# Reworked waits for handing attention output to the softmax-division stage, and a later slot for the reciprocal

A Trainium2 kernel in raw Bass, reviewed for correctness before it was run.

## The reference

~~~python
import numpy as np
import jax
import jax.numpy as jnp
def _softmax(x, axis=-1):
    return jax.nn.softmax(x, axis=axis)
def _gelu(x):
    return jax.nn.gelu(x, approximate=True)
def _silu(x):
    return jax.nn.silu(x)
def _sigmoid(x):
    return jax.nn.sigmoid(x)
def _layernorm(x, axis=-1, eps=1e-05):
    m = jnp.mean(x, axis=axis, keepdims=True)
    v = jnp.var(x, axis=axis, keepdims=True)
    return (x - m) / jnp.sqrt(v + eps)
def _scatter_add(tgt, idx, src, axis=0):
    return tgt.at[idx].add(src)
def _segment_sum(src, seg, n):
    return jax.ops.segment_sum(src, seg, n)
kernel_name = 'mk_sandwich_d2_jaxref_r8_7757eb'
def setup_inputs(seed: int=0):
    np.random.seed(seed)
    _w = jnp.asarray
    def _L0_attn_setup():
        import jax, jax.numpy as jnp
        import numpy as np
        B, S, D = (1, 256, 512)
        H = 32
        Q_RANK, KV_RANK = (192, 64)
        NOPE, ROPE, VD = (128, 64, 128)
        QD = NOPE + ROPE
        EPS = 1e-06
        THETA = 10000.0
        def _rmsnorm(x, w):
            return x * jax.lax.rsqrt(jnp.mean(x * x, axis=-1, keepdims=True) + EPS) * w
        def _rotate_half(x):
            h = x.shape[-1] // 2
            return jnp.concatenate([-x[..., h:], x[..., :h]], axis=-1)
        def _apply_rope(x, cos, sin):
            xp = jnp.concatenate([x[..., 0::2], x[..., 1::2]], axis=-1)
            return xp * cos + _rotate_half(xp) * sin
        def _mla_forward(hidden_states, Wq_a, q_a_ln_w, Wq_b, Wkv_a, kv_a_ln_w, Wkv_b, Wo):
            b, s, _ = hidden_states.shape
            q = _rmsnorm(hidden_states @ Wq_a, q_a_ln_w) @ Wq_b
            q = q.reshape(b, s, H, QD).transpose(0, 2, 1, 3)
            q_nope, q_pe = (q[..., :NOPE], q[..., NOPE:])
            ckv = hidden_states @ Wkv_a
            compressed, k_pe = (ckv[..., :KV_RANK], ckv[..., KV_RANK:])
            kv = _rmsnorm(compressed, kv_a_ln_w) @ Wkv_b
            kv = kv.reshape(b, s, H, NOPE + VD).transpose(0, 2, 1, 3)
            k_nope, v = (kv[..., :NOPE], kv[..., NOPE:])
            k_pe = k_pe[:, None, :, :]
            inv_freq = 1.0 / THETA ** (jnp.arange(0, ROPE, 2, dtype=jnp.float32) / ROPE)
            freqs = jnp.outer(jnp.arange(s, dtype=jnp.float32), inv_freq)
            emb = jnp.concatenate([freqs, freqs], axis=-1)
            cos = jnp.cos(emb)[None, None].astype(hidden_states.dtype)
            sin = jnp.sin(emb)[None, None].astype(hidden_states.dtype)
            q_pe = _apply_rope(q_pe, cos, sin)
            k_pe = _apply_rope(k_pe, cos, sin)
            qf = jnp.concatenate([q_nope, q_pe], axis=-1)
            kf = jnp.concatenate([k_nope, jnp.broadcast_to(k_pe, (b, H, s, ROPE))], axis=-1)
            scale = QD ** (-0.5)
            scores = jnp.einsum('bhqd,bhkd->bhqk', qf, kf) * scale
            causal = jnp.tril(jnp.ones((s, s), dtype=bool))
            scores = jnp.where(causal, scores, jnp.finfo(scores.dtype).min)
            probs = jax.nn.softmax(scores, axis=-1)
            o = jnp.einsum('bhqk,bhkd->bhqd', probs, v)
            o = o.transpose(0, 2, 1, 3).reshape(b, s, H * VD)
            return o @ Wo
        key = jax.random.key(seed)
        ks = jax.random.split(key, 8)
        std = 0.02
        return {'hidden_states': jax.random.normal(ks[0], (B, S, D), jnp.float32), 'Wq_a': jax.random.normal(ks[1], (D, Q_RANK), jnp.float32) * std, 'q_a_ln_w': jnp.ones((Q_RANK,), jnp.float32), 'Wq_b': jax.random.normal(ks[2], (Q_RANK, H * QD), jnp.float32) * std, 'Wkv_a': jax.random.normal(ks[3], (D, KV_RANK + ROPE), jnp.float32) * std, 'kv_a_ln_w': jnp.ones((KV_RANK,), jnp.float32), 'Wkv_b': jax.random.normal(ks[4], (KV_RANK, H * (NOPE + VD)), jnp.float32) * std, 'Wo': jax.random.normal(ks[5], (H * VD, D), jnp.float32) * std}
    _L0_attn_in = _L0_attn_setup()
    def _L0_ffn_setup():
        import jax, jax.numpy as jnp
        import numpy as np
        B, S, H, I, R = (4, 32, 512, 1792, 4)
        def _anemll_linear(x, w, su, sv):
            w_eff = w * (su @ sv)
            return jnp.einsum('bsh,oh->bso', x, w_eff)
        key = jax.random.key(seed)
        ks = jax.random.split(key, 10)
        sd = 0.02
        return {'x': jax.random.normal(ks[0], (B, S, H), dtype=jnp.float32), 'gate_w': jax.random.normal(ks[1], (I, H), dtype=jnp.float32) * sd, 'gate_su': jax.random.normal(ks[2], (I, R), dtype=jnp.float32) * 0.5, 'gate_sv': jax.random.normal(ks[3], (R, H), dtype=jnp.float32) * 0.5, 'up_w': jax.random.normal(ks[4], (I, H), dtype=jnp.float32) * sd, 'up_su': jax.random.normal(ks[5], (I, R), dtype=jnp.float32) * 0.5, 'up_sv': jax.random.normal(ks[6], (R, H), dtype=jnp.float32) * 0.5, 'down_w': jax.random.normal(ks[7], (H, I), dtype=jnp.float32) * sd, 'down_su': jax.random.normal(ks[8], (H, R), dtype=jnp.float32) * 0.5, 'down_sv': jax.random.normal(ks[9], (R, I), dtype=jnp.float32) * 0.5}
    _L0_ffn_in = _L0_ffn_setup()
    def _L1_attn_setup():
        import jax, jax.numpy as jnp
        import numpy as np
        HEADS = 32
        key = jax.random.key(seed)
        ks = jax.random.split(key, 5)
        H = 512
        B, S = (2, 256)
        w_scale = 1.0 / np.sqrt(H)
        return {'x': jax.random.normal(ks[0], (B, S, H), dtype=jnp.float32), 'attn_qkvw': jax.random.normal(ks[1], (H, 3 * H), dtype=jnp.float32) * w_scale, 'attn_qkvb': jax.random.normal(ks[2], (3 * H,), dtype=jnp.float32) * 0.02, 'attn_ow': jax.random.normal(ks[3], (H, H), dtype=jnp.float32) * w_scale, 'attn_ob': jax.random.normal(ks[4], (H,), dtype=jnp.float32) * 0.02}
    _L1_attn_in = _L1_attn_setup()
    def _L1_ffn_setup():
        import jax, jax.numpy as jnp
        import numpy as np
        GROUP_SIZE = 32
        def dequantize(qweight, scales, zeros, dtype):
            out_f, in_f = qweight.shape
            w = qweight.astype(dtype).reshape(-1, GROUP_SIZE)
            w = (w - zeros) * scales
            return w.reshape(out_f, in_f)
        key = jax.random.key(seed)
        k1, k2, k3, k4, k5 = jax.random.split(key, 5)
        B, S, IN, OUT = (4, 256, 512, 512)
        n_groups = OUT * IN // GROUP_SIZE
        x = jax.random.normal(k1, (B, S, IN), dtype=jnp.float32)
        qweight = jax.random.randint(k2, (OUT, IN), 0, 32, dtype=jnp.int32)
        scales = jax.random.uniform(k3, (n_groups, 1), dtype=jnp.float32) * 0.01 + 0.0001
        zeros = jax.random.randint(k4, (n_groups, 1), 0, 32).astype(jnp.float32)
        bias = jax.random.normal(k5, (OUT,), dtype=jnp.float32) * 0.02
        return {'x': x, 'qweight': qweight, 'scales': scales, 'zeros': zeros, 'bias': bias}
    _L1_ffn_in = _L1_ffn_setup()
    _d = {'L0_attn_hidden_states': _L0_attn_in['hidden_states'], 'L0_attn_Wq_a': _L0_attn_in['Wq_a'], 'L0_attn_q_a_ln_w': _L0_attn_in['q_a_ln_w'], 'L0_attn_Wq_b': _L0_attn_in['Wq_b'], 'L0_attn_Wkv_a': _L0_attn_in['Wkv_a'], 'L0_attn_kv_a_ln_w': _L0_attn_in['kv_a_ln_w'], 'L0_attn_Wkv_b': _L0_attn_in['Wkv_b'], 'L0_attn_Wo': _L0_attn_in['Wo'], 'L0_ffn_gate_w': _L0_ffn_in['gate_w'], 'L0_ffn_gate_su': _L0_ffn_in['gate_su'], 'L0_ffn_gate_sv': _L0_ffn_in['gate_sv'], 'L0_ffn_up_w': _L0_ffn_in['up_w'], 'L0_ffn_up_su': _L0_ffn_in['up_su'], 'L0_ffn_up_sv': _L0_ffn_in['up_sv'], 'L0_ffn_down_w': _L0_ffn_in['down_w'], 'L0_ffn_down_su': _L0_ffn_in['down_su'], 'L0_ffn_down_sv': _L0_ffn_in['down_sv'], 'L1_attn_attn_qkvw': _L1_attn_in['attn_qkvw'], 'L1_attn_attn_qkvb': _L1_attn_in['attn_qkvb'], 'L1_attn_attn_ow': _L1_attn_in['attn_ow'], 'L1_attn_attn_ob': _L1_attn_in['attn_ob'], 'L1_ffn_qweight': _L1_ffn_in['qweight'], 'L1_ffn_scales': _L1_ffn_in['scales'], 'L1_ffn_zeros': _L1_ffn_in['zeros'], 'L1_ffn_bias': _L1_ffn_in['bias']}
    _x0 = _d['L0_attn_hidden_states']
    _d['L0_attn_hidden_states'] = jax.random.normal(jax.random.fold_in(jax.random.key(seed), 1), (1, 1024, 512), dtype=_x0.dtype)
    del _x0
    return _d
def reference(L0_attn_hidden_states, L0_attn_Wq_a, L0_attn_q_a_ln_w, L0_attn_Wq_b, L0_attn_Wkv_a, L0_attn_kv_a_ln_w, L0_attn_Wkv_b, L0_attn_Wo, L0_ffn_gate_w, L0_ffn_gate_su, L0_ffn_gate_sv, L0_ffn_up_w, L0_ffn_up_su, L0_ffn_up_sv, L0_ffn_down_w, L0_ffn_down_su, L0_ffn_down_sv, L1_attn_attn_qkvw, L1_attn_attn_qkvb, L1_attn_attn_ow, L1_attn_attn_ob, L1_ffn_qweight, L1_ffn_scales, L1_ffn_zeros, L1_ffn_bias):
    def _L0_attn_ref(hidden_states, Wq_a, q_a_ln_w, Wq_b, Wkv_a, kv_a_ln_w, Wkv_b, Wo):
        import jax, jax.numpy as jnp
        import numpy as np
        B, S, D = (1, 256, 512)
        H = 32
        Q_RANK, KV_RANK = (192, 64)
        NOPE, ROPE, VD = (128, 64, 128)
        QD = NOPE + ROPE
        EPS = 1e-06
        THETA = 10000.0
        def _rmsnorm(x, w):
            return x * jax.lax.rsqrt(jnp.mean(x * x, axis=-1, keepdims=True) + EPS) * w
        def _rotate_half(x):
            h = x.shape[-1] // 2
            return jnp.concatenate([-x[..., h:], x[..., :h]], axis=-1)
        def _apply_rope(x, cos, sin):
            xp = jnp.concatenate([x[..., 0::2], x[..., 1::2]], axis=-1)
            return xp * cos + _rotate_half(xp) * sin
        def _mla_forward(hidden_states, Wq_a, q_a_ln_w, Wq_b, Wkv_a, kv_a_ln_w, Wkv_b, Wo):
            b, s, _ = hidden_states.shape
            q = _rmsnorm(hidden_states @ Wq_a, q_a_ln_w) @ Wq_b
            q = q.reshape(b, s, H, QD).transpose(0, 2, 1, 3)
            q_nope, q_pe = (q[..., :NOPE], q[..., NOPE:])
            ckv = hidden_states @ Wkv_a
            compressed, k_pe = (ckv[..., :KV_RANK], ckv[..., KV_RANK:])
            kv = _rmsnorm(compressed, kv_a_ln_w) @ Wkv_b
            kv = kv.reshape(b, s, H, NOPE + VD).transpose(0, 2, 1, 3)
            k_nope, v = (kv[..., :NOPE], kv[..., NOPE:])
            k_pe = k_pe[:, None, :, :]
            inv_freq = 1.0 / THETA ** (jnp.arange(0, ROPE, 2, dtype=jnp.float32) / ROPE)
            freqs = jnp.outer(jnp.arange(s, dtype=jnp.float32), inv_freq)
            emb = jnp.concatenate([freqs, freqs], axis=-1)
            cos = jnp.cos(emb)[None, None].astype(hidden_states.dtype)
            sin = jnp.sin(emb)[None, None].astype(hidden_states.dtype)
            q_pe = _apply_rope(q_pe, cos, sin)
            k_pe = _apply_rope(k_pe, cos, sin)
            qf = jnp.concatenate([q_nope, q_pe], axis=-1)
            kf = jnp.concatenate([k_nope, jnp.broadcast_to(k_pe, (b, H, s, ROPE))], axis=-1)
            scale = QD ** (-0.5)
            scores = jnp.einsum('bhqd,bhkd->bhqk', qf, kf) * scale
            causal = jnp.tril(jnp.ones((s, s), dtype=bool))
            scores = jnp.where(causal, scores, jnp.finfo(scores.dtype).min)
            probs = jax.nn.softmax(scores, axis=-1)
            o = jnp.einsum('bhqk,bhkd->bhqd', probs, v)
            o = o.transpose(0, 2, 1, 3).reshape(b, s, H * VD)
            return o @ Wo
        return _mla_forward(hidden_states, Wq_a, q_a_ln_w, Wq_b, Wkv_a, kv_a_ln_w, Wkv_b, Wo)
    def _L0_ffn_ref(x, gate_w, gate_su, gate_sv, up_w, up_su, up_sv, down_w, down_su, down_sv):
        import jax, jax.numpy as jnp
        import numpy as np
        B, S, H, I, R = (4, 32, 512, 1792, 4)
        def _anemll_linear(x, w, su, sv):
            w_eff = w * (su @ sv)
            return jnp.einsum('bsh,oh->bso', x, w_eff)
        a = _anemll_linear(x, gate_w, gate_su, gate_sv)
        b = _anemll_linear(x, up_w, up_su, up_sv)
        d = jax.nn.silu(a) * b
        return _anemll_linear(d, down_w, down_su, down_sv)
    def _L1_attn_ref(x, attn_qkvw, attn_qkvb, attn_ow, attn_ob):
        import jax, jax.numpy as jnp
        import numpy as np
        HEADS = 32
        B, S, H = x.shape
        hd = H // HEADS
        scale = 1.0 / np.sqrt(hd)
        qkv = x @ attn_qkvw + attn_qkvb
        qkv = qkv.reshape(B, S, 3, HEADS, hd)
        q = jnp.transpose(qkv[:, :, 0], (0, 2, 1, 3))
        k = jnp.transpose(qkv[:, :, 1], (0, 2, 1, 3))
        v = jnp.transpose(qkv[:, :, 2], (0, 2, 1, 3))
        scores = jnp.einsum('bhqd,bhkd->bhqk', q, k) * scale
        probs = jax.nn.softmax(scores, axis=-1)
        ctx = jnp.einsum('bhqk,bhkd->bhqd', probs, v)
        ctx = jnp.transpose(ctx, (0, 2, 1, 3)).reshape(B, S, H)
        return ctx @ attn_ow + attn_ob
    def _L1_ffn_ref(x, qweight, scales, zeros, bias):
        import jax, jax.numpy as jnp
        import numpy as np
        GROUP_SIZE = 32
        def dequantize(qweight, scales, zeros, dtype):
            out_f, in_f = qweight.shape
            w = qweight.astype(dtype).reshape(-1, GROUP_SIZE)
            w = (w - zeros) * scales
            return w.reshape(out_f, in_f)
        w = dequantize(qweight, scales, zeros, x.dtype)
        return jnp.einsum('bsi,oi->bso', x, w) + bias
    x = L0_attn_hidden_states
    x = x + _layernorm(_L0_attn_ref(_layernorm(x, axis=-1), L0_attn_Wq_a, L0_attn_q_a_ln_w, L0_attn_Wq_b, L0_attn_Wkv_a, L0_attn_kv_a_ln_w, L0_attn_Wkv_b, L0_attn_Wo), axis=-1)
    x = x + _layernorm(_L0_ffn_ref(_layernorm(x, axis=-1), L0_ffn_gate_w, L0_ffn_gate_su, L0_ffn_gate_sv, L0_ffn_up_w, L0_ffn_up_su, L0_ffn_up_sv, L0_ffn_down_w, L0_ffn_down_su, L0_ffn_down_sv), axis=-1)
    x = x + _layernorm(_L1_attn_ref(_layernorm(x, axis=-1), L1_attn_attn_qkvw, L1_attn_attn_qkvb, L1_attn_attn_ow, L1_attn_attn_ob), axis=-1)
    x = x + _layernorm(_L1_ffn_ref(_layernorm(x, axis=-1), L1_ffn_qweight, L1_ffn_scales, L1_ffn_zeros, L1_ffn_bias), axis=-1)
    return x
_drawn_inputs = setup_inputs
def setup_inputs(seed=0):
    import zlib
    import numpy as np
    out = dict(_drawn_inputs(seed))
    spreads = {'L0_attn_q_a_ln_w': (1.0, 0.6), 'L0_attn_kv_a_ln_w': (1.0, 0.2)}
    factors = {'L1_ffn_bias': 8.0}
    for name, (base, spread) in spreads.items():
        noise = np.random.default_rng([zlib.crc32(name.encode()), seed]).standard_normal(out[name].shape)
        drawn = base * np.exp(spread * noise) if base else spread * noise
        out[name] = jnp.asarray(drawn.astype(out[name].dtype))
    for name, factor in factors.items():
        out[name] = (out[name] * factor).astype(out[name].dtype)
    return out
~~~

## The kernel before

This version passed the check below.

Parts that the change does not touch are left out, as marked.

~~~python
import concourse.bass as bass
from concourse import mybir
from contextlib import ExitStack
F32 = mybir.dt.float32
F32R = mybir.dt.float32r
BF16 = mybir.dt.bfloat16
I32 = mybir.dt.int32
ALU = mybir.AluOpType
ACT = mybir.ActivationFunctionType
AX = mybir.AxisListType
P = 128
S = 1024
D = 512
NT = S // P
ND = D // P
BANK = 512
NHALF = S // BANK
LN_EPS = 1e-5
H = 32
QR, CR = 192, 64
NOPE, ROPE, VD = 128, 64, 128
PAIRS = H // 2
RMS_EPS = 1e-6
MLA_SCALE = float((NOPE + ROPE) ** -0.5)
PACK = 2 * (2 * P + CR + CR + D)
INNER = 1792
NI = INNER // P
RANK = 4
RIGHT = 2 * INNER + D
SIDES = RIGHT + 2 * D + INNER
HD = 16
GROUPS = H // 4
MHA_SCALE = float(HD ** -0.5)
QGROUP = 32
# ... lines 35 to 38 left out
class Semaphores:
    def __init__(self, nc, name):
        self.nc, self.name, self.taken = nc, name, []
    def __call__(self, name):
        self.taken.append(self.nc.alloc_semaphore(name=f"{self.name}_{name}"))
# ... lines 44 to 47 left out
def norm_block(nc, name, x, hT, ident, project=None, out_dram=None, x_dram=None, scalar_work=None, vector_work=None,
               sync_work=None, projected=None, sync_first=None, sync_each=None, pool_work=None):
    with ExitStack() as ctx:
        sem = lambda n: ctx.enter_context(nc.semaphore(f"{name}_{n}"))
        sb = lambda n, s, d=F32: ctx.enter_context(nc.sbuf_tensor(f"{name}_{n}", s, d))
# ... lines 53 to 64 left out
        py = [ctx.enter_context(nc.psum_tensor(f"{name}_py{i}", [P, D], F32)) for i in range(2)]
        pt = [ctx.enter_context(nc.psum_tensor(f"{name}_pt{i}", [P, ND, P], F32)) for i in range(2)]
# ... lines 67 to 201 left out
def front(nc, io, ident, m, x, h, pe_scratch, rows_scratch):
    sem = Semaphores(nc, "fr")
    with ExitStack() as ctx:
        sb = lambda n, s, d=F32: ctx.enter_context(nc.sbuf_tensor(f"fr_{n}", s, d))
        NCH = H * ROPE // BANK
        HPC = BANK // ROPE
        NROT = NT * NCH
        BATCH = 2
        NB = NT // BATCH
        HN = 4
        WCUT = 8
# ... lines 213 to 229 left out
        ps = [ctx.enter_context(nc.psum_tensor(f"fr_ps{i}", [P, BANK], F32)) for i in range(8)]
# ... lines 231 to 504 left out
def mla_heads(nc, io, ident, m, h, pe_scratch, r_scratch, a_scratch):
    sem = Semaphores(nc, "mh")
    with ExitStack() as ctx:
        sb = lambda n, s, d=F32: ctx.enter_context(nc.sbuf_tensor(f"mh_{n}", s, d))
# ... lines 509 to 526 left out
        score_ps = [ctx.enter_context(nc.psum_tensor(f"mh_score{i}", [P, S], F32)) for i in range(2)]
        turn_ps = [ctx.enter_context(nc.psum_tensor(f"mh_turn{i}", [P, 4, P], F32)) for i in range(2)]
        mix_ps = ctx.enter_context(nc.psum_tensor("mh_mix", [P, BANK], F32))
        prep_ps = ctx.enter_context(nc.psum_tensor("mh_prep", [P, BANK], F32))
# ... lines 531 to 536 left out
        turns_ready, dve_turned, act_turned = sem("turns_ready"), sem("dve_turned"), sem("act_turned")
        inverse_ready, row_out, spread_in = sem("inverse_ready"), sem("row_out"), sem("spread_in")
        mix_ready, mix_taken, mixed_out, a_loaded = sem("mix_ready"), sem("mix_taken"), sem("mixed_out"), m["a_loaded"]
        block = ctx.enter_context(nc.Block())
        SLOTS = 2 * NT
        LAST = PAIRS - 1
        TAIL = slice(0, QR - P)
# ... lines 544 to 613 left out
        def _(pe):
# ... lines 615 to 636 left out
            def prep_rows(i, half):
                pe.wait_ge(prep_used, row_no(i, half))
                pe.wait_ge(inverse_ready, 2 * i + half + 1)
                nc.tensor.transpose(prep_ps[0:8, 0:P], inverse[:, half, :], ident[:]).then_inc(prep_ready, 1)
            def scores(i, s):
# ... lines 642 to 799 left out
        def _(dve):
# ... lines 801 to 836 left out
            def invert(i, half):
                dve.wait_ge(probs_ready, SLOTS * i + 8 * (half + 1))
                if i:
                    dve.wait_ge(prep_ready, row_no(i - 1, half) + 1)
                nc.vector.reciprocal(inverse[:, half, :], sums[:, i % 2, half, :]).then_inc(inverse_ready, 1)
            def take_mix(i, half):
                n = 2 * i + half
# ... lines 844 to 901 left out
def mla_output(nc, io, ident, m, h, sides, w_in, work, a_scratch, x_dram_out):
    with ExitStack() as ctx:
        sem = lambda n: ctx.enter_context(nc.semaphore(f"mo_{n}"))
        sb = lambda n, s, d=F32: ctx.enter_context(nc.sbuf_tensor(f"mo_{n}", s, d))
        w_hi, w_lo, a_in, a_loaded = m["w_hi"], m["w_lo"], m["a_in"], m["a_loaded"]
        x = sb("x", [P, NT, D])
        LEFT, DOWN = 4 * RIGHT // P, 4 * (SIDES - RIGHT) // P
# ... lines 909 to 953 left out
def ffn_inner(nc, io, h, sides, w_in, work, d, down_hi, down_lo):
    with ExitStack() as ctx:
        sem = lambda s: ctx.enter_context(nc.semaphore(f"ff_{s}"))
        sb = lambda n, s, dt=F32: ctx.enter_context(nc.sbuf_tensor(f"ff_{n}", s, dt))
# ... lines 958 to 964 left out
        scale_ps = ctx.enter_context(nc.psum_tensor("ff_scale", [P, 3 * D], F32))
        gate_ps = [ctx.enter_context(nc.psum_tensor(f"ff_gate{i}", [P, BANK], F32)) for i in range(2)]
        up_ps = [ctx.enter_context(nc.psum_tensor(f"ff_up{i}", [P, BANK], F32)) for i in range(2)]
# ... lines 968 to 977 left out
        def _(pe):
# ... lines 979 to 987 left out
            def products(it):
                pe.wait_ge(split, it + 1)
                for half in range(NHALF):
                    wait(pe, d_ready, 2 * it + half - 1)
                    for n, (out, ready) in enumerate(((gate_ps, gate_ready), (up_ps, up_ready))):
                        for k in range(ND):
                            cols = slice(n * D + k * P, n * D + (k + 1) * P)
                            for m, (weights, h) in enumerate(((w_hi, hT_hi), (w_hi, hT_lo), (w_lo, hT_hi))):
                                final = nc.tensor.matmul(out[half][:], weights[:, it % 2, cols], h[:, k, half_of(half)],
                                                         start=k == 0 and m == 0, stop=k == ND - 1 and m == 2)
                        final.then_inc(ready, 1)
            scales(0)
            for it in range(NI):
# ... lines 1001 to 1047 left out
def mha_inputs(nc, io, h, spare, w_hi, w_lo, hi, lo, scratch):
    with ExitStack() as ctx:
        sem = lambda s: ctx.enter_context(nc.semaphore(f"ai_{s}"))
        sb = lambda n, s, dt=F32: ctx.enter_context(nc.sbuf_tensor(f"ai_{n}", s, dt))
# ... lines 1052 to 1055 left out
        ps = [ctx.enter_context(nc.psum_tensor(f"ai_ps{i}", [P, BANK], F32)) for i in range(4)]
        w_in, bias_in = [sem(f"w_in{c}") for c in range(3)], sem("bias_in")
        w_hi_ready, w_ready, ready, full_ready, hi_ready, lo_ready = (sem(s) for s in (
            "w_hi_ready", "w_ready", "ready", "full_ready", "hi_ready", "lo_ready"))
        part_out, v_ready, v_out = [sem(f"part_out{i}") for i in range(3)], sem("v_ready"), [sem(f"v_out{i}") for i in range(2)]
        block = ctx.enter_context(nc.Block())
        NQK = 2 * ND * NHALF
        of = lambda part, c: part[:, ND * c:ND * (c + 1), :]
        @block.sync
        def _(sp):
            for c in range(3):
                sp.dma_start(w[c], io["qkv_w"][:, :, c * D:(c + 1) * D]).then_inc(w_in[c], 16)
                if c == 0:
                    for dst, src in ((bias_qk[:], io["bias_qk"]), (bias_v[:], io["bias_v"])):
                        sp.dma_start(dst, src).then_inc(bias_in, 16)
            for n in range(NQK):
                blk, half = divmod(n, NHALF)
                for part, buf, done in ((0, hi, hi_ready), (1, lo, lo_ready)):
                    sp.wait_ge(done, n + 1)
                    sp.dma_start(scratch["qk"][part, blk * P:(blk + 1) * P, half * BANK:(half + 1) * BANK],
                                 buf[:, n % 3, :].bitcast(F32)
                                 ).then_inc(part_out[n % 3], 16)
            for t in range(NT):
                sp.wait_ge(v_ready, t + 1)
                sp.dma_start(scratch["v"][t * P:(t + 1) * P, :], values[t % 2].rearrange("p h r -> p (h r)")
                             ).then_inc(v_out[t % 2], 16)
            for i in range(3):
                sp.wait_ge(part_out[i], 32 * len(range(i, NQK, 3)))
            for i in range(2):
                sp.wait_ge(v_out[i], 16 * NT // 2)
        @block.tensor
        def _(pe):
            for n in range(NQK + NT):
                wait(pe, full_ready, min(n - 3, NQK))
                wait(pe, v_ready, n - 3 - NQK)
                blk, half = divmod(n, NHALF)
                c = blk // ND if n < NQK else 2
                pe.wait_ge(w_ready, c + 1)
                for k in range(ND):
                    for m, (a, b) in enumerate(((0, 0), (0, 1), (1, 0))):
                        weights = of((w_hi, w_lo)[a], c)
                        if n < NQK:
                            left, right = weights[:, k, blk % ND * P:(blk % ND + 1) * P], h[b][:, k, half * BANK:(half + 1) * BANK]
                        else:
                            left, right = h[b][:, k, (n - NQK) * P:(n - NQK + 1) * P], weights[:, k, :]
                        last = nc.tensor.matmul(ps[n % 4][:], left, right, start=k == 0 and m == 0, stop=k == ND - 1 and m == 2)
                last.then_inc(ready, 1)
        @block.scalar
        def _(act):
            def upper(c):
                act.wait_ge(w_in[c], 16)
                nc.scalar.copy(of(w_hi, c), w[c]).then_inc(w_hi_ready, 1)
            upper(0)
            act.wait_ge(bias_in, 32)
            for n in range(NQK):
                blk = n // NHALF
                if n in (1, 3):
                    upper((n + 1) // 2)
                act.wait_ge(ready, n + 1)
                wait(act, lo_ready, n - 2)
                nc.scalar.activation(full[:, n % 3, :], ps[n % 4][:], ACT.Identity, bias=bias_qk[:, blk:blk + 1]
                                     ).then_inc(full_ready, 1)
        @block.vector
        def _(dve):
            def lower(c):
                dve.wait_ge(w_hi_ready, c + 1)
                nc.vector.tensor_tensor(of(w_lo, c), w[c], of(w_hi, c).bitcast(F32), ALU.subtract).then_inc(w_ready, 1)
            for v in values:
                nc.vector.memset(v[:, :, HD:2 * HD], 1.0)
            lower(0)
            for n in range(NQK):
                if n in (1, 3):
                    lower((n + 1) // 2)
                dve.wait_ge(full_ready, n + 1)
                if n >= 3:
                    dve.wait_ge(part_out[n % 3], 32 * (n // 3))
                nc.vector.tensor_copy(hi[:, n % 3, :], full[:, n % 3, :]).then_inc(hi_ready, 1)
                dve.wait_ge(hi_ready, n + 1)
                nc.vector.tensor_tensor(lo[:, n % 3, :], full[:, n % 3, :], hi[:, n % 3, :].bitcast(F32), ALU.subtract
                                        ).then_inc(lo_ready, 1)
            dve.wait_ge(bias_in, 32)
            for t in range(NT):
                dve.wait_ge(ready, NQK + t + 1)
                if t >= 2:
                    dve.wait_ge(v_out[t % 2], 16 * (t // 2))
                nc.vector.tensor_tensor(values[t % 2][:, :, 0:HD], ps[(NQK + t) % 4][:].rearrange("p (h r) -> p h r", h=H),
                                        bias_v[:].rearrange("p (h r) -> p h r", h=H), ALU.add).then_inc(v_ready, 1)
class Shares:
    def __init__(self, nc, layer, scratch):
        sem = lambda n: layer.enter_context(nc.semaphore(f"as_{n}"))
        sb = lambda n, s, d=F32: layer.enter_context(nc.sbuf_tensor(f"as_{n}", s, d))
        self.nc, self.inverse_rows = nc, scratch["inverse_mha"]
        self.hi, self.lo = sb("c_hi", [P, ND, S], F32R), sb("c_lo", [P, ND, S], F32R)
        self.c, self.spread = sb("c", [P, S]), sb("spread", [P, S])
        self.sums = [sb(f"sums{i}", [P, 16]) for i in range(NHALF)]
        self.inverse = [sb(f"inverse{i}", [P, 16]) for i in range(NHALF)]
        self.c_in, self.sums_in, self.inverse_out, self.spread_in = (
            [sem(f"{n}{i}") for i in range(NHALF)] for n in ("c_in", "sums_in", "inverse_out", "spread_in"))
        self.inverse_ready, self.multiplied, self.hi_ready, self.ready = (
            sem(n) for n in ("inverse_ready", "multiplied", "hi_ready", "ready"))
    def place(self, g, half):
        return slice(64 * (g % 2), 64 * (g % 2) + 64), slice(half * BANK, (half + 1) * BANK)
    def put(self, sp, g, half, out, out_taken):
        rows, cols = self.place(g, half)
        sp.wait_ge(out_taken, NHALF * g + half + 1)
        wait(sp, self.ready, NHALF * (g - 1) + half + 1)
        sp.dma_start(self.sums[half][:], out[HD:P:2 * HD, g % 2, cols]).then_inc(self.sums_in[half], 16)
        for n in range(4):
            first = rows.start + n * HD
            sp.dma_start(self.c[first:first + HD, cols], out[2 * HD * n:2 * HD * n + HD, g % 2, cols]).then_inc(self.c_in[half], 16)
    def free_out(self, act, g, half):
        wait(act, self.c_in[half], 64 * (g - 1))
        wait(act, self.sums_in[half], 16 * (g - 1))
    def invert(self, dve, b):
        g, half = divmod(b, NHALF)
        dve.wait_ge(self.sums_in[half], 16 * (g + 1))
        wait(dve, self.inverse_out[half], 16 * g)
        self.nc.vector.reciprocal(self.inverse[half][:], self.sums[half][:]).then_inc(self.inverse_ready, 1)
    def spread_inverse(self, sp, g, half):
        rows, cols = self.place(g, half)
        sp.wait_ge(self.inverse_ready, NHALF * g + half + 1)
        sp.dma_start(self.inverse_rows[g, half], self.inverse[half][:]).then_inc(self.inverse_out[half], 16)
        sp.wait_ge(self.inverse_out[half], 16 * (g + 1))
        wait(sp, self.ready, NHALF * (g - 2) + half + 1)
        heads = self.inverse_rows[g, half].rearrange("(n t) q -> n (t q)", n=4).unsqueeze(1)
        sp.dma_start(self.spread[rows, cols], heads.to_broadcast([4, HD, BANK])).then_inc(self.spread_in[half], 16)
    def divide(self, pool, g, half):
        rows, cols = self.place(g, half)
        b, k = NHALF * g + half, g // 2
        pool.wait_ge(self.c_in[half], 64 * (g + 1))
        pool.wait_ge(self.spread_in[half], 16 * (g + 1))
        self.nc.gpsimd.tensor_tensor(self.c[rows, cols], self.c[rows, cols], self.spread[rows, cols], ALU.mult
                                     ).then_inc(self.multiplied, 1)
        pool.wait_ge(self.multiplied, b + 1)
        self.nc.gpsimd.tensor_copy(self.hi[rows, k, cols], self.c[rows, cols]).then_inc(self.hi_ready, 1)
        pool.wait_ge(self.hi_ready, b + 1)
        self.nc.gpsimd.tensor_tensor(self.lo[rows, k, cols], self.c[rows, cols], self.hi[rows, k, cols].bitcast(F32), ALU.subtract
                                     ).then_inc(self.ready, 1)
        pool.wait_ge(self.ready, b + 1)
def mha_heads(nc, io, scratch, later, shares):
    with ExitStack() as ctx:
        sem = lambda s: ctx.enter_context(nc.semaphore(f"ah_{s}"))
        sb = lambda n, s, dt=F32: ctx.enter_context(nc.sbuf_tensor(f"ah_{n}", s, dt))
        PARTS = 3 * HD
        DEPTH = 3
        NUNIT = NHALF * NT
        UNITS = GROUPS * NUNIT
        HALF_MAX = 4 * NT
        NMAX = NHALF * HALF_MAX
        TOTAL = NMAX * GROUPS
        PER_UNIT = NMAX // NUNIT
        LEAD = 6 * PER_UNIT
        FIRST = HALF_MAX + 4
        STACK_DMAS = 12
        q_stack = [sb(f"q_stack{i}", [P, 2, S], F32R) for i in range(DEPTH)]
        k_stack = [sb(f"k_stack{i}", [P, 2, S], F32R) for i in range(DEPTH)]
        v = [sb(f"v{i}", [P, NT, 4 * 2 * HD]) for i in range(DEPTH)]
        out = sb("out", [P, 2, S])
        raw, codes = sb("raw", [P, D]), sb("codes", [P, D], I32)
        zeros, scales = sb("zeros", [P, D]), sb("scales", [P, D])
        bias_f, bias_hi, bias_lo = (sb(n, [P, 2 * D // P]) for n in ("bias_f", "bias_hi_part", "bias_lo_part"))
        minus_half = sb("minus_half", [P, TOTAL])
        minus_max = [sb(f"minus_max{i}", [P, 32]) for i in range(NHALF)]
        rows = [sb(f"rows{i}", [32, P]) for i in range(NHALF)]
        probs = sb("probs", [P, 4, 2 * BANK])
        ring = ctx.enter_context(nc.psum_tensor("ah_ring", [P, 3, BANK], F32))
        score_ps = [ctx.enter_context(nc.psum_tensor(f"ah_score{i}", [P, 2, BANK], F32)) for i in range(2)]
        mix_ps = ctx.enter_context(nc.psum_tensor("ah_mix", [P, BANK], F32))
        later_in, weights_in, pool_done = sem("later_in"), sem("weights_in"), sem("pool_done")
        bias_split, weights_used, bias_in = sem("bias_split"), sem("weights_used"), sem("bias_in")
        stacks_in = [sem(f"stacks_in{i}") for i in range(DEPTH)]
        v_in = [sem(f"v_in{i}") for i in range(DEPTH)]
        rows_in = [sem(f"rows_in{i}") for i in range(NHALF)]
        max_ready, max_taken, cleared, max_joined, rows_ready = (sem(s) for s in (
            "max_ready", "max_taken", "cleared", "max_joined", "rows_ready"))
        scores_ready, probs_ready, mixed, out_taken = (sem(s) for s in ("scores_ready", "probs_ready", "mixed", "out_taken"))
        block = ctx.enter_context(nc.Block())
        qk_rows = scratch["qk"].rearrange("part (kind g p c d) s -> part kind g p d c s", kind=2, g=GROUPS, p=2, c=2)
        v_rows = scratch["v"].rearrange("(t p) n -> p t n", p=P)
        rows_01 = scratch["rows_01"].rearrange("n (h s) -> n h s", h=4)
        stack_rows = lambda p, count: slice(64 * p, 64 * p + count)
        def maxima_before(n, stage):
            at = lambda unit: min(FIRST + 7 * unit, HALF_MAX + LEAD + PER_UNIT * unit, TOTAL)
            now, then = at(n), at(n + 1)
            return (now, min(now + (then - now + 1) // 2, then), min(now + (3 * (then - now) + 2) // 4, then))[stage]
        @block.sync
        def _(sp):
            def load(g):
                a = g % DEPTH
                wait(sp, scores_ready, 2 * NUNIT * (g - DEPTH + 1))
                for p in range(2):
                    for kind, stack, parts in ((0, q_stack[a], (0, 0, 1)), (1, k_stack[a], (0, 1, 0))):
                        for n, part in enumerate(parts):
                            sp.dma_start(stack[64 * p + n * HD:64 * p + (n + 1) * HD, :, :].bitcast(F32),
                                         qk_rows[part, kind, g, p]).then_inc(stacks_in[a], 16)
                wait(sp, mixed, NUNIT * (g - DEPTH + 1))
                sp.dma_start(v[a][:], v_rows[:, :, 4 * g * 2 * HD:4 * (g + 1) * 2 * HD]).then_inc(v_in[a], 16)
            def put_ones(a):
                for p in range(2):
                    row = 64 * p + PARTS
                    sp.dma_start(k_stack[a][row:row + 1, :, :].bitcast(F32), rows_01[1:2, 0:2]).then_inc(stacks_in[a], 16)
            def put_max(g, half):
                sp.wait_ge(rows_ready, NHALF * g + half + 1)
                for head in range(4):
                    p, c = divmod(head, 2)
                    row = 64 * p + PARTS
# ... lines 1262 to 1334 left out
            def maximum(m):
                g, n = divmod(m, NMAX)
                t, c, half, p = n // 8, n // 4 % 2, n // 2 % 2, n % 2
                a = g % DEPTH
                if n == 0:
                    pe.wait_ge(stacks_in[a], 16 * (STACK_DMAS * (g // DEPTH + 1) + 2))
                return nc.tensor.matmul(ring[:, m % 3, :], q_stack[a][stack_rows(p, PARTS), c, t * P:(t + 1) * P],
                                        k_stack[a][stack_rows(p, PARTS), c, half * BANK:(half + 1) * BANK], start=True, stop=True)
            def one_maximum(m):
                wait(pe, max_taken, m - 2)
                maximum(m).then_inc(max_ready, 1)
            def scores(g, u, c):
                a = g % DEPTH
                half, j = divmod(u, NT)
                if j == 0 and c == 0:
                    pe.wait_ge(rows_in[half], 16 * 4 * (g + 1))
                wait(pe, probs_ready, 2 * (NUNIT * g + u) + c - 1)
                for p in range(2):
                    rows = stack_rows(p, PARTS + 1)
                    last = nc.tensor.matmul(score_ps[c][:, p, :], k_stack[a][rows, c, j * P:(j + 1) * P],
                                            q_stack[a][rows, c, half * BANK:(half + 1) * BANK], start=True, stop=True)
                last.then_inc(scores_ready, 1)
            def mix(g, u):
                a = g % DEPTH
                half, j = divmod(u, NT)
                if u == 0:
                    wait(pe, v_in[a], 16 * (g // DEPTH + 1))
                if j == 0:
                    wait(pe, out_taken, NHALF * g + half)
                wait(pe, probs_ready, 2 * (NUNIT * g + u + 1))
                for head in range(4):
                    p, c = divmod(head, 2)
                    rows = slice(32 * head, 32 * head + 32)
                    last = nc.tensor.matmul(mix_ps[rows, :], v[a][:, j, rows], probs[:, 2 * (u % 2) + c, p * BANK:(p + 1) * BANK],
                                            start=j == 0, stop=j == NT - 1)
                last.then_inc(mixed, 1)
            done = 0
            for n in range(UNITS + 1):
                for stage in range(3):
                    while done < maxima_before(n, stage):
                        one_maximum(done)
                        done += 1
                    if n < UNITS and stage < 2:
                        scores(n // NUNIT, n % NUNIT, stage)
                    if n and stage == 2:
                        mix((n - 1) // NUNIT, (n - 1) % NUNIT)
        @block.scalar
        def _(act):
            def take_out(g, half):
                wait(act, mixed, NUNIT * g + NT * (half + 1))
                shares.free_out(act, g, half)
                nc.scalar.copy(out[:, g % 2, half * BANK:(half + 1) * BANK], mix_ps[:]).then_inc(out_taken, 1)
            def exp(g, u, c):
                wait(act, scores_ready, 2 * (NUNIT * g + u) + c + 1)
                wait(act, mixed, NUNIT * g + u - 1)
                nc.scalar.activation(probs[:, 2 * (u % 2) + c, :], score_ps[c][:].rearrange("p e n -> p (e n)"),
                                     ACT.Exp, scale=MHA_SCALE).then_inc(probs_ready, 1)
            for g in range(GROUPS):
                for u in range(NUNIT):
                    exp(g, u, 0)
                    exp(g, u, 1)
                    if u == 0 and g:
                        take_out(g - 1, 1)
                    if u == NT:
                        take_out(g, 0)
            take_out(GROUPS - 1, 1)
        @block.vector
        def _(dve):
            def take_one(m):
                dve.wait_ge(max_ready, m + 1)
                nc.vector.reduce_max(minus_half[:, m:m + 1], ring[:, m % 3, :], AX.X, negate=True).then_inc(max_taken, 1)
            def join(b):
                half = b % NHALF
                if b < NHALF:
                    dve.wait_ge(cleared, NHALF)
                dve.wait_ge(max_taken, HALF_MAX * (b + 1))
                wait(dve, rows_ready, b - 1)
                halves = minus_half[:, HALF_MAX * b:HALF_MAX * (b + 1)].rearrange("q (t c two p) -> q t c two p", c=2, two=2, p=2)
                nc.vector.tensor_tensor(minus_max[half][:, 0:16].rearrange("q (p c t) -> q t c p", p=2, c=2),
                                        halves[:, :, :, 0, :], halves[:, :, :, 1, :], ALU.min).then_inc(max_joined, 1)
            def turn(b):
                half = b % NHALF
                dve.wait_ge(max_joined, b + 1)
                wait(dve, rows_in[half], 16 * 4 * (b // NHALF))
                for k in range(4):
                    quarter = slice(32 * k, 32 * k + 32)
                    last = nc.vector.transpose(rows[half][:, quarter], minus_max[half][quarter, :])
                last.then_inc(rows_ready, 1)
            for half in range(NHALF):
                nc.vector.memset(minus_max[half][:], 0.0).then_inc(cleared, 1)
            m, joined, turned, inverted = 0, 0, 0, 0
            while m < TOTAL:
                take_one(m)
                m += 1
                if turned < joined:
                    turn(turned)
                    turned += 1
                if m - 2 >= HALF_MAX * (joined + 1):
                    join(joined)
                    joined += 1
                if m >= HALF_MAX * (inverted + 1) + LEAD + 13 * PER_UNIT:
                    shares.invert(dve, inverted)
                    inverted += 1
            for b in range(turned, NHALF * GROUPS):
                if b >= joined:
                    join(b)
                turn(b)
            for b in range(inverted, NHALF * GROUPS - 1):
                shares.invert(dve, b)
def mha_tail(nc, ident, x, later, shares, out_dram):
    with ExitStack() as ctx:
        sem = lambda n: ctx.enter_context(nc.semaphore(f"at_{n}"))
        sb = lambda n, s, d=F32: ctx.enter_context(nc.sbuf_tensor(f"at_{n}", s, d))
        eps = sb("eps", [P, 1])
        stats, mv = sb("stats", [P, 2, 6]), sb("mv", [P, 3, NT, 2])
        std, rstd, shift = (sb(n, [P, 3, NT]) for n in ("std", "rstd", "shift"))
        yn, zn, hn = sb("yn", [P, 2, D]), sb("zn", [P, 2, D]), sb("hn", [P, 2, D])
        hT_hi, hT_lo = sb("hT_hi", [P, 2, ND, P], F32R), sb("hT_lo", [P, 2, ND, P], F32R)
        py = [ctx.enter_context(nc.psum_tensor(f"at_py{i}", [P, D], F32)) for i in range(2)]
        pz = [ctx.enter_context(nc.psum_tensor(f"at_pz{i}", [P, D], F32)) for i in range(2)]
        pt = [ctx.enter_context(nc.psum_tensor(f"at_pt{i}", [P, ND, P], F32)) for i in range(2)]
        eps_set, dve_done = sem("eps_set"), sem("dve_done")
        y_ready, z_ready, t_ready, y_used, z_used, t_used = (sem(n) for n in (
            "y_ready", "z_ready", "t_ready", "y_used", "z_used", "t_used"))
        hT_hi_ready, hn_ready, summed, out_sum, stored = (sem(n) for n in ("hT_hi_ready", "hn_ready", "summed", "out_sum", "stored"))
        Y, X, Z = range(3)
        var_ready, std_ready, scale_ready = ([sem(f"{n}{i}") for i in range(3)] for n in ("var_ready", "std_ready", "scale_ready"))
        block = ctx.enter_context(nc.Block())
        tokens = lambda t: slice(t * P, (t + 1) * P)
        STEPS = NT + 4
        @block.sync
        def _(sp):
            shares.spread_inverse(sp, GROUPS - 1, 1)
            for t in range(NT):
                sp.wait_ge(out_sum, t + 1)
                sp.dma_start(out_dram[tokens(t), :], x[:, t, :]).then_inc(stored, 16)
            sp.wait_ge(stored, 16 * NT)
        @block.gpsimd
        def _(pool):
            shares.divide(pool, GROUPS - 1, 1)
        @block.tensor
        def _(pe):
            def linear(out, left, weights, bias):
                nc.tensor.matmul(out[:], later["ones"][:], later["bias"][:, bias, :], start=True, stop=False)
                for k in range(ND):
                    for a, b in ((0, 0), (0, 1), (1, 0)):
                        last = nc.tensor.matmul(out[:], left[a][:, k, :], weights[b][:, k, :], start=False, stop=(k, a) == (ND - 1, 1))
                return last
            def project(t):
                if t % 4 == 0:
                    pe.wait_ge(shares.ready, NHALF * (GROUPS - 1) + t // 4 + 1)
                wait(pe, y_used, t - 1)
                linear(py[t % 2], (shares.hi[:, :, tokens(t)], shares.lo[:, :, tokens(t)]), later["w_out"], 0).then_inc(y_ready, 1)
            def turn(t):
                pe.wait_ge(hn_ready, t + 1)
                wait(pe, t_used, t - 1)
                for k in range(ND):
                    last = nc.tensor.transpose(pt[t % 2][:, k, :], hn[:, t % 2, k * P:(k + 1) * P], ident[:])
                last.then_inc(t_ready, 1)
            def second(t):
                pe.wait_ge(t_used, t + 1)
                wait(pe, z_used, t - 1)
                linear(pz[t % 2], (hT_hi[:, t % 2, :, :], hT_lo[:, t % 2, :, :]), later["w_lin"], 1).then_inc(z_ready, 1)
            for n in range(STEPS):
                if n < NT:
                    project(n)
                if 0 <= n - 2 < NT:
                    turn(n - 2)
                if 0 <= n - 3 < NT:
                    second(n - 3)
        @block.scalar
        def _(act):
            def root(kind, t):
                act.wait_ge(var_ready[kind], t + 1)
                nc.scalar.activation(std[:, kind, t:t + 1], mv[:, kind, t, 1:2], ACT.Sqrt, bias=eps[:, 0:1]
                                     ).then_inc(std_ready[kind], 1)
            def normed(kind, t, out, source):
                act.wait_ge(scale_ready[kind], t + 1)
                return nc.scalar.activation(out, source, ACT.Identity, scale=rstd[:, kind, t:t + 1], bias=shift[:, kind, t:t + 1])
            def take_x(t):
                root(X, t)
                wait(act, t_ready, t - 1)
                normed(X, t, hn[:, t % 2, :], x[:, t, :]).then_inc(hn_ready, 1)
            def take_z(t):
                root(Z, t)
                wait(act, out_sum, t - 1)
                normed(Z, t, zn[:, t % 2, :], pz[t % 2][:]).then_inc(z_used, 1)
            def take_turned(t):
                act.wait_ge(t_ready, t + 1)
                wait(act, z_ready, t - 1)
                nc.scalar.copy(hT_hi[:, t % 2, :, :], pt[t % 2][:]).then_inc(hT_hi_ready, 1)
            def take_y(t):
                root(Y, t)
                wait(act, summed, t - 1)
                normed(Y, t, yn[:, t % 2, :], py[t % 2][:]).then_inc(y_used, 1)
            act.wait_ge(eps_set, 1)
            for n in range(STEPS + 1):
                if 0 <= n - 1 < NT:
                    take_x(n - 1)
                if 0 <= n - 4 < NT:
                    take_z(n - 4)
# ... lines 1536 to 1581 left out
def two_layers(nc, io, out_dram):
    with ExitStack() as ctx:
        sb = lambda n, s, dt=F32: ctx.enter_context(nc.sbuf_tensor(n, s, dt))
        dram = lambda n, shape: nc.dram_tensor(f"{n}_scratch", shape, F32, kind="Internal").ap()
# ... lines 1586 to 1592 left out
        with ExitStack() as first:
            sb = lambda n, s, dt=F32: first.enter_context(nc.sbuf_tensor(n, s, dt))
            h = (sb("h_hi", [P, ND, S], F32R), sb("h_lo", [P, ND, S], F32R))
            shared = sb("shared", [P, 7 * S], F32R)
            w_in = [first.enter_context(nc.semaphore(f"ff_w_in{i}")) for i in range(2)]
            sides = shared[0:3 * RANK, 0:SIDES]
            with ExitStack() as layer:
                sb = lambda n, s, dt=F32: layer.enter_context(nc.sbuf_tensor(n, s, dt))
# ... lines 1601 to 1607 left out
                m["a_loaded"] = [layer.enter_context(nc.semaphore(f"a_loaded{n}")) for n in range(2)]
                m["sides_in"] = layer.enter_context(nc.semaphore("sides_in"))
                mla_heads(nc, io, ident, m, h, scratch["pe"], scratch["inverse"], scratch["a"])
                mla_output(nc, io, ident, m, h, sides, w_in, flat_x, scratch["a"], x_dram_out)
            with ExitStack() as layer:
                sb = lambda n, s, dt=F32: layer.enter_context(nc.sbuf_tensor(n, s, dt))
# ... lines 1614 to 1618 left out
                d_hi_ready, d_lo_ready, used = (layer.enter_context(nc.semaphore(f"fp_{n}")) for n in ("d_hi", "d_lo", "used"))
# ... lines 1620 to 1636 left out
        with ExitStack() as layer:
            sb = lambda n, s, dt=F32: layer.enter_context(nc.sbuf_tensor(n, s, dt))
# ... lines 1639 to 1644 left out
def layouts(i):
# ... lines 1646 to 1662 left out
    sin = np.repeat(np.sin(angle), 2, 1).astype(np.float32) * np.tile(np.array([1, -1], np.float32), ROPE // 2)
# ... lines 1664 to 1688 left out
def kernel(**inputs):
# ... lines 1690 to 1694 left out
    io = {k[3:]: nc.dram_tensor(k, v.shape, mybir.dt.from_np(v.dtype), kind="ExternalInput").ap() for k, v in arrays.items()}
    out = nc.dram_tensor("out", (S, D), F32, kind="ExternalOutput").ap()
# ... lines 1697 to 1700 left out
~~~

## The change

The change lets the copy of a head group's unnormalised output into `c` and `sums` start before GpSimd has finished dividing the previous group. `c` has two row places chosen by group parity, so `put` now waits only for the division of group g-2. Explicit waits on `c_in` and `inverse_ready` cover the counter and the `sums` buffer that the older, stronger wait also protected. The reciprocal moves one unit later in the Vector stream so that its input has more time to arrive.

~~~diff
--- before.py
+++ after.py
@@ -1157,9 +1157,11 @@
         return slice(64 * (g % 2), 64 * (g % 2) + 64), slice(half * BANK, (half + 1) * BANK)
     def put(self, sp, g, half, out, out_taken):
         rows, cols = self.place(g, half)
         sp.wait_ge(out_taken, NHALF * g + half + 1)
-        wait(sp, self.ready, NHALF * (g - 1) + half + 1)
+        wait(sp, self.ready, NHALF * (g - 2) + half + 1)
+        wait(sp, self.c_in[half], 64 * g)
+        wait(sp, self.inverse_ready, NHALF * (g - 1) + half + 1)
         sp.dma_start(self.sums[half][:], out[HD:P:2 * HD, g % 2, cols]).then_inc(self.sums_in[half], 16)
         for n in range(4):
             first = rows.start + n * HD
             sp.dma_start(self.c[first:first + HD, cols], out[2 * HD * n:2 * HD * n + HD, g % 2, cols]).then_inc(self.c_in[half], 16)
@@ -1431,9 +1433,9 @@
                     turned += 1
                 if m - 2 >= HALF_MAX * (joined + 1):
                     join(joined)
                     joined += 1
-                if m >= HALF_MAX * (inverted + 1) + LEAD + 13 * PER_UNIT:
+                if m >= HALF_MAX * (inverted + 1) + LEAD + 14 * PER_UNIT:
                     shares.invert(dve, inverted)
                     inverted += 1
             for b in range(turned, NHALF * GROUPS):
                 if b >= joined:
~~~

## The check

The check is the build for the chip, then a run in the instruction-level simulator with its race detector on. The run must end, and the outputs must be finite and agree with the reference within bounds. The ways it can end:

A. it passes
B. a data race: two accesses to the same memory (SBUF, PSUM or DRAM) that nothing orders, a PSUM bank conflict among them
C. a semaphore race: a wait that different increments can meet, or an increment or clear that is not ordered with a wait and can change what the wait sees
D. deadlock or hang: instructions wait on each other for ever, whether the build finds the cycle, the simulator stops, or the run times out
E. NaN or inf turns up in an output or on the way
F. wrong values: finite, but they differ from the reference by more than the check allows
G. a read of memory that was never written or still holds another tile's data, or an access out of bounds
H. the build refuses the kernel: no space, an operand or instruction that the hardware rules do not allow, or a check of the builder such as low-precision accumulation
I. the chip stops the program with an error

## The review, before the run

The old `wait(sp, self.ready, NHALF * (g - 1) + half + 1)` meant that divide(g-1, half) had finished. Everything it ordered, directly or through later instructions, needs a replacement. Below, b = 2g + half.

**`c`.** `place` alternates 64 rows by `g % 2`, so put(g) overwrites the rows of g-2. The new wait on `ready` for g-2 follows the last GpSimd read of `c`, the `lo` subtract. Safe.

**`c_in[half]`.** Each put adds 64. put(g) first waits for 64·g, so its four DMAs start after all earlier ones have landed. The waits in `divide` (64·(g+1)) and `free_out` (64·(g-1)) can each be met by one set of increments only. Safe.

**`sums[half]` and `sums_in[half]`.** put(g) waits for `inverse_ready` ≥ 2(g-1)+half+1, so invert(g-1, half) has read `sums`. That invert had itself waited for `sums_in` ≥ 16·g. Safe.

**`out`.** `free_out` waits for both readers of group g-2 before Scalar overwrites that parity. Safe.

**`inverse[half]`, `inverse_out`, `inverse_rows`.** Vector waits for `inverse_out` ≥ 16·g before rewriting. The sync engine waits for 16·(g+1) before reading DRAM back, and the DRAM rows are distinct per (g, half). Safe.

**`spread` memory.** It uses the same parity places, and `spread_inverse` waits for `ready` of g-2. The bytes are separate.

**`spread_in[half]`.** This is the place that deserves the least trust. `divide` runs `pool.wait_ge(self.spread_in[half], 16 * (g + 1))`, and each `spread_inverse` adds 16 by DMA.
- Before the change, spread(g) needed invert(g), which needed put(g), which needed `ready` of g-1. divide(g-1) had therefore already waited for spread(g-1) to land, so only one spread DMA per half could be outstanding.
- Now the chain reaches only `ready` of g-2. None of the other waits (`c_in`, `inverse_ready`, `inverse_out`) is a wait on `spread_in`.
- Example with half 0: spread(1,0) waits for `inverse_ready` ≥ 3 and `inverse_out[0]` ≥ 32. Its `ready` threshold is -1, as is put(1,0)'s. put(1,0) adds `c_in[0]` ≥ 64 and `inverse_ready` ≥ 1. None implies `spread_in[0]` ≥ 16.
- So spread(1,0) may add to the counter while divide(0,0) still waits for 16, and increments of spread(0,0) or of spread(1,0) can meet that wait.
- A later put does not rescue it. Only put(b+2) waits for `ready` of b-2, and its output is taken about eleven units after invert(b). For b = 14 no put(16) exists; put(15) asks for `ready` ≥ 12, where 13 would be needed.

The Trainium skill's DMA page says that DMAs on one queue do not complete in order, and that two in flight on one semaphore can satisfy a wait before the earlier one has landed. The rest of the kernel avoids this with `v_out[t % 2]`, `part_out[n % 3]` and per-half counters. In practice the spreads are about 16 units apart and probably never overlap, so values would likely be right. A detector working from ordering would still object. The omitted sync and GpSimd lines could hold another wait, but a weight-loading wait is unlikely to cover every group.

**Reciprocal slot.** HALF_MAX = 32, LEAD = 24, PER_UNIT = 4, so the threshold moves from 32b+108 to 32b+112, that is from unit 8b+13 to 8b+14. The last mix of b is at n = 8b+8, with about 32b+92 maxima issued, so `put` can still complete first. turn(b+3) comes near 32b+132, and the next score half needs rows only at unit 8b+16. The in-loop inverts still end at b = 12, with 13 and 14 after the loop and 15 in the tail. put(15) needs `inverse_ready` ≥ 14, which invert(13) supplies without needing put(15). No cycle is visible.

**Shapes, dtypes, numerics, initialisation, space.** No operand, buffer or arithmetic changes.

Chances: A 0.25, B 0.06, C 0.62, D 0.04, E 0.005, F 0.01, G 0.005, H 0.005, I 0.005.

Forecast: C

## The result

The version failed with a semaphore race.

~~~text
SemaphoreRace: SP (I-12634) increments semaphore 163:as_spread_in0 from 16 to 32 and is not ordered after Pool (I-12954)'s wait for it >= 16, which can be met by SP (I-12583) (incremented it to 16) and also by this update: on hardware the wait may pass after either.
~~~

## The repair

A later version passed the same check. Against the failing version:

~~~diff
--- before.py
+++ after.py
@@ -1143,55 +1143,54 @@
 class Shares:
     def __init__(self, nc, layer, scratch):
         sem = lambda n: layer.enter_context(nc.semaphore(f"as_{n}"))
         sb = lambda n, s, d=F32: layer.enter_context(nc.sbuf_tensor(f"as_{n}", s, d))
         self.nc, self.inverse_rows = nc, scratch["inverse_mha"]
         self.hi, self.lo = sb("c_hi", [P, ND, S], F32R), sb("c_lo", [P, ND, S], F32R)
         self.c, self.spread = sb("c", [P, S]), sb("spread", [P, S])
         self.sums = [sb(f"sums{i}", [P, 16]) for i in range(NHALF)]
         self.inverse = [sb(f"inverse{i}", [P, 16]) for i in range(NHALF)]
-        self.c_in, self.sums_in, self.inverse_out, self.spread_in = (
-            [sem(f"{n}{i}") for i in range(NHALF)] for n in ("c_in", "sums_in", "inverse_out", "spread_in"))
+        self.sums_in, self.inverse_out = ([sem(f"{n}{i}") for i in range(NHALF)] for n in ("sums_in", "inverse_out"))
+        self.c_in, self.spread_in = ([[sem(f"{n}_{r}{i}") for i in range(NHALF)] for r in range(2)] for n in ("c_in", "spread_in"))
         self.inverse_ready, self.multiplied, self.hi_ready, self.ready = (
             sem(n) for n in ("inverse_ready", "multiplied", "hi_ready", "ready"))
     def place(self, g, half):
         return slice(64 * (g % 2), 64 * (g % 2) + 64), slice(half * BANK, (half + 1) * BANK)
     def put(self, sp, g, half, out, out_taken):
         rows, cols = self.place(g, half)
         sp.wait_ge(out_taken, NHALF * g + half + 1)
         wait(sp, self.ready, NHALF * (g - 2) + half + 1)
-        wait(sp, self.c_in[half], 64 * g)
         wait(sp, self.inverse_ready, NHALF * (g - 1) + half + 1)
         sp.dma_start(self.sums[half][:], out[HD:P:2 * HD, g % 2, cols]).then_inc(self.sums_in[half], 16)
         for n in range(4):
             first = rows.start + n * HD
-            sp.dma_start(self.c[first:first + HD, cols], out[2 * HD * n:2 * HD * n + HD, g % 2, cols]).then_inc(self.c_in[half], 16)
+            sp.dma_start(self.c[first:first + HD, cols], out[2 * HD * n:2 * HD * n + HD, g % 2, cols]).then_inc(self.c_in[g % 2][half], 16)
     def free_out(self, act, g, half):
-        wait(act, self.c_in[half], 64 * (g - 1))
+        wait(act, self.c_in[g % 2][half], 64 * (g // 2))
         wait(act, self.sums_in[half], 16 * (g - 1))
     def invert(self, dve, b):
         g, half = divmod(b, NHALF)
         dve.wait_ge(self.sums_in[half], 16 * (g + 1))
         wait(dve, self.inverse_out[half], 16 * g)
         self.nc.vector.reciprocal(self.inverse[half][:], self.sums[half][:]).then_inc(self.inverse_ready, 1)
     def spread_inverse(self, sp, g, half):
         rows, cols = self.place(g, half)
         sp.wait_ge(self.inverse_ready, NHALF * g + half + 1)
         sp.dma_start(self.inverse_rows[g, half], self.inverse[half][:]).then_inc(self.inverse_out[half], 16)
         sp.wait_ge(self.inverse_out[half], 16 * (g + 1))
         wait(sp, self.ready, NHALF * (g - 2) + half + 1)
         heads = self.inverse_rows[g, half].rearrange("(n t) q -> n (t q)", n=4).unsqueeze(1)
-        sp.dma_start(self.spread[rows, cols], heads.to_broadcast([4, HD, BANK])).then_inc(self.spread_in[half], 16)
+        sp.dma_start(self.spread[rows, cols], heads.to_broadcast([4, HD, BANK])).then_inc(self.spread_in[g % 2][half], 16)
     def divide(self, pool, g, half):
         rows, cols = self.place(g, half)
         b, k = NHALF * g + half, g // 2
-        pool.wait_ge(self.c_in[half], 64 * (g + 1))
-        pool.wait_ge(self.spread_in[half], 16 * (g + 1))
+        pool.wait_ge(self.c_in[g % 2][half], 64 * (k + 1))
+        pool.wait_ge(self.spread_in[g % 2][half], 16 * (k + 1))
         self.nc.gpsimd.tensor_tensor(self.c[rows, cols], self.c[rows, cols], self.spread[rows, cols], ALU.mult
                                      ).then_inc(self.multiplied, 1)
         pool.wait_ge(self.multiplied, b + 1)
         self.nc.gpsimd.tensor_copy(self.hi[rows, k, cols], self.c[rows, cols]).then_inc(self.hi_ready, 1)
         pool.wait_ge(self.hi_ready, b + 1)
         self.nc.gpsimd.tensor_tensor(self.lo[rows, k, cols], self.c[rows, cols], self.hi[rows, k, cols].bitcast(F32), ALU.subtract
                                      ).then_inc(self.ready, 1)
         pool.wait_ge(self.ready, b + 1)
 def mha_heads(nc, io, scratch, later, shares):
~~~

## Which parts matter

Each of these was run through the same check:

- only the part of the repair at lines 1162 to 1162 (from `wait(sp, self.c_in[half], 64 * g)`) of the failing version: failed with a semaphore race, as before

## Why

The fault is the relaxed `ready` wait in `put` together with a counter that both row places share. `spread_inverse` adds 16 to `self.spread_in[half]` for every group. `divide` waits with `pool.wait_ge(self.spread_in[half], 16 * (g + 1))`. That wait means "group g's spread has landed" only if the next group's spread cannot yet be adding to the same counter.

The numbers in the message fix the trips. On `as_spread_in0` (half 0), each spread adds 16. The step to 16 is therefore spread(0,0), the step from 16 to 32 is spread(1,0), and the Pool wait for 16 is in divide(0,0).

Before the change, put(1,0) waited for `ready` ≥ 2·0+0+1 = 1. Only divide(0,0) supplies that count, and it does so after its own wait on `spread_in`. The path then ran on:
1. put(1,0) raises `sums_in[0]`.
2. invert(1,0) waits for that and raises `inverse_ready`.
3. spread(1,0) waits for `inverse_ready`.

So the step to 32 came after the Pool wait.

After the change, put(1,0) asks `ready` for 2·(-1)+0+1 = -1, which a count starting at zero already meets. Its two added waits are `c_in[0]` ≥ 64 and `inverse_ready` ≥ 1. The first shows that put(0,0) landed, the second that invert(0,0) ran. Neither shows that spread(0,0) landed or that divide(0,0) passed its wait. In spread(1,0) itself, `ready` is again asked for -1, and `inverse_out[0]` ≥ 32 concerns the DMAs into DRAM. spread(1,0) may add before divide(0,0) has passed its wait, and increments of either spread can meet the wait for 16. By the printed waits the same gap is open between spread(g) and divide(g-1) for later groups, though the left-out sync and GpSimd lines are not shown and the message names only this pair.

The repair makes `spread_in` one semaphore per row place and half. spread(0,0) now raises `spread_in[0][0]` and spread(1,0) raises `spread_in[1][0]`. The next increment of `spread_in[0][0]` is spread(2,0), and the line `wait(sp, self.ready, NHALF * (g - 2) + half + 1)` makes it wait for `ready` ≥ 1, which follows divide(0,0)'s wait. The threshold `16 * (k + 1)` with k = g // 2 counts only spreads into the same place. This is a real cure: a wait can be met only by the DMA whose bytes it guards.

`c_in` is split the same way. The division wait on `ready` of g-2 then orders its increments too, so `wait(sp, self.c_in[half], 64 * g)` is no longer needed. The new `free_out` threshold `64 * (g // 2)` still means that group g-2's put has landed. In the failing version that explicit wait already kept successive puts of one half apart, so by the code the `c_in` split is not what removes this report.

Line 1162 run alone, that is, deleting that wait, still failed with a semaphore race. The deletion is therefore not the cure. Which semaphore that run reported is not printed.

The move to `14 * PER_UNIT` did not have to be undone: the passing version keeps it.

By the code, splitting only `spread_in`, with its increment and its wait, should be enough (not run). Another candidate is a wait for `spread_in[half]` ≥ 16·g in `spread_inverse` before the spread DMA, after the pattern of the `c_in` wait in `put` (not run). The evidence does not settle whether a further report would have followed the first.

## On a chip

For the reported pair it could do harm only if spread(0,0) is still in flight when spread(1,0) starts: the Trainium skill's DMA page says two in-flight DMAs on one semaphore can meet a wait before the earlier has landed, and GpSimd could then multiply `c` by bytes of `spread` not yet written. By the loop thresholds the reciprocals of one half are 64 maxima, or 16 units, apart, so an overlap looks unlikely. No chip run is shown.

## The review in hindsight

The forecast was right, down to the semaphore and the pair of groups. The deciding step was to list what the old `ready` wait had ordered through later instructions, and then to evaluate each remaining wait for spread(1,0): "Its `ready` threshold is -1, as is put(1,0)'s" and "None implies `spread_in[0]` ≥ 16." The message reports that pair, spread(1,0) against divide(0,0).

The review also separated bytes from counters. It found the `spread` memory safe by row place and still questioned `spread_in`, which the places share. Its clearing of `c_in` fits the code, since put(g) waits for 64·g before adding more.

It left 0.25 for a pass and noted that the omitted sync and GpSimd lines could hold another wait. The result shows that no such wait ordered this pair. The run shows no step of the argument to be wrong.

## What to carry to other kernels

When a wait is weakened from trip g-1 to trip g-2 because a buffer has two places, list every counter that the old wait ordered, including those raised several instructions later on other engines. For each DMA completion counter that the places share, check whether two DMAs can now be in flight on it. If they can, split it by place or add a wait that keeps them apart, and then check what orders the next increment of each counter against the earlier wait on it. Put the numbers of the first two trips into each remaining wait: a threshold of zero or less orders nothing. The Trainium skill's DMA page gives the rule as one semaphore per in-flight slot, not one per stream.
